# A change to a kernel

A Trainium2 kernel in raw Bass. Each change is traced through the code before it is run; then its result is given, and at the end why.

## The inputs

The reference program's inputs, by name, type and shape:

~~~text
L0_attn_x: float32 [2, 2048, 256]
L0_attn_Wq1: float32 [256, 256]
L0_attn_Wq2: float32 [256, 256]
L0_attn_Wk1: float32 [256, 256]
L0_attn_Wk2: float32 [256, 256]
L0_attn_Wv: float32 [256, 512]
L0_attn_Wo: float32 [512, 256]
L0_attn_lq1: float32 [16, 16]
L0_attn_lk1: float32 [16, 16]
L0_attn_lq2: float32 [16, 16]
L0_attn_lk2: float32 [16, 16]
L0_ffn_w1_w: float32 [1024, 256]
L0_ffn_w1_s: float32 [1024]
L0_ffn_w2_w: float32 [1024, 256]
L0_ffn_w2_s: float32 [1024]
L0_ffn_h1_w: float32 [1024, 1024]
L0_ffn_h1_s: float32 [1024]
L0_ffn_h2_w: float32 [1024, 1024]
L0_ffn_h2_s: float32 [1024]
L0_ffn_w3_w: float32 [256, 1024]
L0_ffn_w3_s: float32 [256]
~~~

## The kernel

This version passes the check below. Parts that the changes do not touch are left out, as marked.

~~~python
import math
from contextlib import ExitStack
import concourse.bass as bass
from concourse import mybir
F32 = mybir.dt.float32
F32R = mybir.dt.float32r
BF16 = mybir.dt.bfloat16
I32 = mybir.dt.int32
ACT = mybir.ActivationFunctionType
ALU = mybir.AluOpType
AXIS = mybir.AxisListType
BATCH, SEQ, EMBED = 2, 2048, 256
HEADS, HEAD_DIM = 16, 16
VALUE_DIM = 2 * HEAD_DIM
HIDDEN = 1024
TOKENS = BATCH * SEQ
PARTS = 128
TILE = 512
SUBS = TILE // PARTS
TILES = TOKENS // TILE
BLOCKS = TOKENS // PARTS
EC = EMBED // PARTS
# ... lines 23 to 34 left out
HALF_ROWS = 64
ONES_ROW = 32
KINDS = ("q1", "q2", "k1", "k2")
CHUNK = HIDDEN
FFN_CHUNKS = {"w1t": (0, 2), "w2t": (2, 4), "h1t": (4, 12), "h2t": (12, 20), "w3t": (20, 22)}
CHUNKS = 22
EARLY_CHUNKS = 7
LAYERS = 2 * HC
SAFE_BOUND = 30.0
BOUND_MARGIN = 1.02
def ffn_views(whole):
    views = {name: whole[:, a:b, :] for name, (a, b) in FFN_CHUNKS.items()}
    views["w3t"] = views["w3t"].rearrange("p a (c e) -> p (a c) e", e=EMBED)
    return views
def layer_kernel(nc, x, xt, wqk, wv, wo, lq1, lk1, lq2, lk2, ffn, scales, s3, out):
    qk_raw = nc.dram_tensor("qk_raw", (2, EMBED, 2, TOKENS), F32, kind="Internal").ap()
    values = nc.dram_tensor("values", (HEADS, PARTS, BLOCKS, VALUE_DIM), F32, kind="Internal").ap()
    shift = nc.dram_tensor("shift", (SHIFT_ROWS, HEADS, 2, TOKENS), F32, kind="Internal").ap()
    ones = nc.dram_tensor("ones", (HALF_ROWS - SCORE_ROWS, TOKENS), F32, kind="Internal").ap()
    diffs = nc.dram_tensor("diffs", (BLOCKS, PARTS, HEADS, VALUE_DIM), F32, kind="Internal").ap()
    with ExitStack() as ctx:
        def sb(name, shape, dt=F32):
            return ctx.enter_context(nc.sbuf_tensor(name, shape, dt))
# ... lines 58 to 64 stand in the diff
        )
        for n, name in enumerate(("s1", "s2", "hs1", "hs2")):
            keep[name] = keep["scales"][:, n, :]
        finish = ctx.enter_context(Room(nc, "finish"))
        sems, finish_credits = finish_sems(finish)
        max_sems, max_credits = maximum_sems(finish)
        attn_sems, attn_credits = attention_sems(finish)
        with ExitStack() as weights:
            whole = weights.enter_context(nc.sbuf_tensor("ffn_r", [PARTS, CHUNKS, CHUNK], F32R))
            rounded = ffn_views(whole)
            early = early_buffers(nc)
            with Room(nc, "heads") as room:
                heads = first_head_buffers(room)
                project_phase(nc, keep, whole, heads, xt, wqk, wv, (lq1, lk1, lq2, lk2), ffn, (scales, s3),
                              qk_raw, values, shift, ones, finish_credits + max_credits + attn_credits)
                more_head_buffers(room, heads)
                maximum_phase(nc, keep, max_sems, heads, qk_raw, shift, ones)
                attention_phase(nc, keep, attn_sems, heads, early, qk_raw, shift, ones, values, ffn, whole, x, wo, diffs)
            finish_phase(nc, keep, sems, "split", True, rounded, early, attn_sems["stored"], x, wo, diffs, out)
        whole_w = sb("ffn_f", [PARTS, CHUNKS, CHUNK])
        load_weights_phase(nc, keep, ffn, whole_w)
        finish_phase(nc, keep, sems, "full", False, ffn_views(whole_w), None, attn_sems["stored"], x, wo, diffs, out)
class Room:
    def __init__(self, nc, phase):
        self.nc, self.phase, self.ctx = nc, phase, ExitStack()
    def __enter__(self):
        return self
    def __exit__(self, *a):
        return self.ctx.__exit__(*a)
    def sb(self, name, shape, dt=F32):
        return self.ctx.enter_context(self.nc.sbuf_tensor(f"{self.phase}_{name}", shape, dt))
    def twins(self, name, shape):
        with self.nc.sbuf_tensor(f"{self.phase}_{name}_raw", shape, F32) as raw:
            pass
        return raw, self.sb(name, shape, F32R)
    def ps(self, name, shape):
        return self.ctx.enter_context(self.nc.psum_tensor(f"{self.phase}_{name}", shape, F32))
    def sem(self, name):
# ... lines 103 to 108 stand in the diff
def project_phase(nc, keep, rounded, heads, xt_in, wqk_in, wv_in, lam_in, ffn, ffn_s, qk_raw, values, shift, ones, later_credits):
    scales, s3 = ffn_s
    M_TILES = len(KINDS) * EC
    BANKS = 4
    COPIES = 6
    STAGES = 2
    PASSES = [(0, 0), (1, 0), (0, 1)]
    LAST = TILES - 1
    q0, k0, v0, spare = heads["q_raw"][0], heads["k_raw"][0], heads["v"][0], heads["spare"]
    with Room(nc, "proj") as room:
        wqk_raw, wqk_low = room.twins("wqk_low", [PARTS, len(KINDS), EC, EMBED])
        wqk = [room.sb("wqk_high", [PARTS, len(KINDS), EC, EMBED], F32R), wqk_low]
        wv_raw, wv_low = room.twins("wv_low", [PARTS, EC * HEADS, VALUE_DIM])
        wv = [room.sb("wv_high", [PARTS, EC * HEADS, VALUE_DIM], F32R), wv_low]
        wv_mean = room.sb("wv_mean", [PARTS, EC * HEADS])
        lam_sb = spare[:, :, :].bitcast(F32).rearrange("p n (m c) -> p (n m) c", m=2)
        lam_sum = room.sb("lam_sum", [PARTS, 2, HEADS])
        lam_exp = room.sb("lam_exp", [PARTS, 2, HEADS])
        row_sums = room.sb("row_sums", [PARTS, 2, 2])
        xt_twins = [room.twins(f"xt{u}_low", [PARTS, EC, TILE]) for u in range(2)]
        xt_raw = [raw for raw, _ in xt_twins]
        xt = [[room.sb(f"xt{u}_high", [PARTS, EC, TILE], F32R), low] for u, (_, low) in enumerate(xt_twins)]
        copies = [room.sb(f"copies{n}", [PARTS, TILE]) for n in range(COPIES)]
        biggest = room.sb("biggest", [PARTS, 2, M_TILES // 2, TILES])
        big_col = room.sb("big_col", [PARTS, 2])
        big_all = room.sb("big_all", [PARTS, 2])
        v_sb = [room.sb(f"v{u}", [PARTS, HEADS, SUBS, VALUE_DIM]) for u in range(2)]
        stage = [room.sb(f"stage{n}", [PARTS, CHUNK]) for n in range(STAGES)]
        ident = keep["ident"]
        qk_ps = [room.ps(f"qk_ps{n}", [PARTS, TILE]) for n in range(BANKS)]
        v_ps = [room.ps(f"v_ps{s}", [PARTS, HEADS, VALUE_DIM]) for s in range(SUBS)]
        wqk_loaded = [room.sem(f"wqk_loaded{n}") for n in range(len(KINDS))]
        wv_loaded = room.sem("wv_loaded")
        lam_loaded = room.sem("lam_loaded")
# ... lines 143 to 148 stand in the diff
        preset_stored = room.sem("preset_stored")
        rows_set = room.sem("rows_set")
        ones_done = room.sem("ones_done")
        row_vec = room.sem("row_vec")
        wqk_high_done = room.sem("wqk_high_done")
        wqk_ready = room.sem("wqk_ready")
        wv_centred = room.sem("wv_centred")
        wv_high_done = room.sem("wv_high_done")
        wv_ready = room.sem("wv_ready")
        lam_ready = room.sem("lam_ready")
        exp_done = room.sem("exp_done")
        lam_done = room.sem("lam_done")
        xt_high = room.sem("xt_high")
        xt_ready = room.sem("xt_ready")
        w_rounded = room.sem("w_rounded")
        compared = room.sem("compared")
        qk_projected = room.sem("qk_projected")
        qk_copied = room.sem("qk_copied")
        qk_measured = room.sem("qk_measured")
        copy_stored = [room.sem(f"copy_stored{n}") for n in range(COPIES)]
        v_projected = room.sem("v_projected")
        v_copied = room.sem("v_copied")
        v0_copied = room.sem("v0_copied")
        v_stored = [room.sem(f"v_stored{u}") for u in range(2)]
# ... lines 173 to 177 left out
        def value_tile(t, m):
            s = m - (M_TILES - SUBS) if t == 0 else m
# ... lines 180 to 188 left out
        def _(sp):
# ... lines 190 to 205 left out
            for t in range(TILES):
                for m in range(M_TILES):
                    n = M_TILES * t + m
                    kind, c = divmod(m, EC)
                    if m == 1 and 1 <= t < LAST:
                        sp.wait_ge(qk_projected, M_TILES * t)
                        sp.wait_ge(v_projected, SUBS * t)
                        load_x(t + 1)
                    sp.wait_ge(qk_copied, n + 1)
# ... lines 215 to 231 left out
            for u in range(2):
                sp.wait_ge(v_stored[u], 16 * (TILES // 2))
            for n in range(M_TILES * TILES, M_TILES * TILES + COPIES):
                sp.wait_ge(copy_stored[n % COPIES], copy_free(n))
        @block.gpsimd
        def _(pool):
            for a, value in enumerate((1.0, 0.0)):
                pool.memset(v_sb[a][:, 0:HEADS // 2, :, :], value).then_inc(preset_set, 1)
            pool.memset(ident[:, :], 0.0).then_inc(ident_done, 1)
            pool.wait_ge(ident_done, 1)
            pool.affine_select(out=ident[:, :], in_=ident[:, :], compare_op=ALU.not_equal, fill=1.0, base=0,
# ... lines 243 to 254 left out
            for t in range(TILES):
# ... lines 256 to 260 left out
        def _(act):
# ... lines 262 to 273 left out
            for t in range(TILES):
                for m in range(M_TILES):
                    n = M_TILES * t + m
# ... lines 277 to 280 left out
                    nc.scalar.copy(copies[n % COPIES][:, :], qk_ps[n % BANKS][:, :]).then_inc(qk_copied, 1)
# ... lines 282 to 295 left out
                    if (t, m) == (0, M_TILES - 1):
# ... lines 297 to 299 left out
        def _(dve):
            def low_x(t):
                dve.wait_ge(xt_high, t + 1)
                nc.vector.tensor_tensor(xt[t % 2][1][:, :, :], xt_raw[t % 2][:, :, :], xt[t % 2][0][:, :, :].bitcast(F32), ALU.subtract).then_inc(xt_ready, 1)
            def low_w(n):
                dve.wait_ge(wqk_high_done, n + 1)
                nc.vector.tensor_tensor(wqk[1][:, n, :, :], wqk_raw[:, n, :, :], wqk[0][:, n, :, :].bitcast(F32), ALU.subtract).then_inc(wqk_ready, 1)
            def compare(k):
                dve.wait_ge(w_rounded, k + 1)
                nc.vector.scalar_tensor_tensor(stage[k % STAGES][:, :], rounded[:, k, :].bitcast(F32), 1.0, stage[k % STAGES][:, :],
                                               ALU.mult, ALU.not_equal, accum_out=keep["counts"][:, k:k + 1]).then_inc(compared, 1)
            def lam_products():
                dve.wait_ge(lam_loaded, 16 * 4)
                for n in range(2):
                    nc.vector.tensor_tensor(lam_sb[:, 2 * n, :], lam_sb[:, 2 * n, :], lam_sb[:, 2 * n + 1, :], ALU.mult).then_inc(lam_ready, 1)
                dve.wait_ge(lam_ready, 2)
                for n in range(2):
                    nc.vector.tensor_reduce(lam_sum[:, n, :], lam_sb[:, 2 * n, :].rearrange("p (h d) -> p h d", h=HEADS), AXIS.X, ALU.add).then_inc(lam_ready, 1)
            def mark_rows():
                dve.wait_ge(ident_done, 2)
                by_half = ident[:, :].rearrange("p (s r) -> p s r", s=2)
                for which, places in enumerate((QUERY_PLACES, KEY_PLACES)):
                    nc.vector.tensor_reduce(row_sums[:, which, :], by_half[:, :, place_rows(0, places.index(1))], AXIS.X, ALU.add).then_inc(row_vec, 1)
# ... lines 323 to 328 stand in the diff
            dve.wait_ge(wv_loaded, 16)
            nc.vector.tensor_reduce(wv_mean[:, :], wv_raw[:, :, :], AXIS.X, ALU.add).then_inc(wv_centred, 1)
            dve.wait_ge(wv_centred, 1)
            nc.vector.scalar_tensor_tensor(wv_raw[:, :, :], wv_mean[:, :].unsqueeze(2).to_broadcast([PARTS, EC * HEADS, VALUE_DIM]),
                                           -1.0 / VALUE_DIM, wv_raw[:, :, :], ALU.mult, ALU.add).then_inc(wv_centred, 1)
            dve.wait_ge(wv_high_done, 1)
            nc.vector.tensor_tensor(wv[1][:, :, :], wv_raw[:, :, :], wv[0][:, :, :].bitcast(F32), ALU.subtract).then_inc(wv_ready, 1)
            for t in range(TILES):
                for m in range(M_TILES):
                    n = M_TILES * t + m
                    which = m // EC // 2
                    dve.wait_ge(qk_copied, n + 1)
                    nc.vector.tensor_reduce(biggest[:, which, m % (M_TILES // 2), bass.ts(t, 1)], copies[n % COPIES][:, :], AXIS.X, ALU.max,
                                            apply_absolute_value=True).then_inc(qk_measured, 1)
                    if m == CHUNK_AT and t < EARLY_CHUNKS:
                        compare(t)
                    if t == 0 and m == 5:
                        lam_products()
                    if t == 0 and m == 6:
                        mark_rows()
                    if t == 1 and m == 0:
                        dve.wait_ge(exp_done, 1)
                        nc.vector.scalar_tensor_tensor(keep["neg_lam"][:, :], lam_exp[:, 1, :], -LAM_INIT, lam_exp[:, 0, :], ALU.add, ALU.subtract)
                        dve.wait_ge(row_vec, 4)
                    if m in CUT_AT and t > 0:
                        name = CUT_AT[m]
                        first = 0 if name == "q" else 2 * EC
                        for kind in range(2):
                            made = M_TILES * (t - 1) + first + kind * EC
                            dve.wait_ge(copy_stored[made % COPIES], copy_free(made + COPIES))
                        i = 2 * (t - 1) + (name == "k")
                        cut_piece(nc, dve, heads[f"{name}_raw"][0][:, bass.ts(t - 1, TILE)], heads[name][0][:, bass.ts(t - 1, TILE)], spare[:, 0, :],
                                  keep["low_rows"][:, (name == "k"):(name == "k") + 1], cut_high, i, cut_done)
                    if m == X_AT + 1 and t < LAST:
                        low_x(t + 1)
            dve.wait_ge(qk_measured, TILES * M_TILES)
            nc.vector.tensor_reduce(big_col[:, 0:2], biggest[:, :, :, :].rearrange("p w m t -> p w (m t)"), AXIS.X, ALU.max).then_inc(big_ready, 1)
            dve.wait_ge(big_reduced, 1)
            bound = keep["bound"]
            nc.vector.tensor_tensor(bound[:, 0:1], big_all[:, 0:1], big_all[:, 1:2], ALU.mult).then_inc(flag_steps, 1)
            dve.wait_ge(flag_steps, 1)
            nc.vector.tensor_scalar(bound[:, 1:2], bound[:, 0:1], HEAD_DIM * BOUND_MARGIN, None, ALU.mult).then_inc(flag_steps, 1)
            dve.wait_ge(flag_steps, 2)
            nc.vector.tensor_scalar(keep["exact"][:, :], bound[:, 1:2], SAFE_BOUND / SCALE, None, ALU.is_gt).then_inc(flag_steps, 1)
            nc.vector.scalar_tensor_tensor(keep["safe_row"][:, :], bound[:, 1:2], SAFE_BOUND / SCALE, keep["shift_row"][:, :], ALU.is_le, ALU.mult).then_inc(flag_steps, 1)
            dve.wait_ge(flag_steps, 4)
# ... lines 375 to 380 stand in the diff
                    n = M_TILES * t + m
                    kind, o = divmod(m, EC)
                    if t == 0 and o == 0:
                        pe.wait_ge(wqk_ready, kind + 1)
                    if n >= BANKS:
                        pe.wait_ge(qk_copied, n - BANKS + 1)
                    for c in range(EC):
                        for i, (a, b) in enumerate(PASSES):
                            last = nc.tensor.matmul(qk_ps[n % BANKS][:, :], wqk[a][:, kind, c, o * PARTS:(o + 1) * PARTS], xt[t % 2][b][:, c, :],
                                                    start=(c == 0 and i == 0), stop=(c == EC - 1 and i == len(PASSES) - 1))
                    last.then_inc(qk_projected, 1)
                    s = value_tile(t, m)
                    if s is not None:
                        if t == 0:
                            pe.wait_ge(wv_ready, 1)
                        else:
                            pe.wait_ge(v_copied, SUBS * (t - 1) + s + 1)
                        for c in range(EC):
                            for i, (a, b) in enumerate(PASSES):
# ... lines 400 to 405 stand in the diff
    nc.vector.scalar_tensor_tensor(stack, high.bitcast(F32), low_rows, raw, ALU.mult, ALU.add).then_inc(made, 1)
    dve.wait_ge(made, i + 1)
QUERY_PLACES = (0, 0, 1)
KEY_PLACES = (0, 1, 0)
PIECE = TILE
PIECES = TOKENS // PIECE
STACK_DMAS = 2 * 4
def place_rows(s, place):
    return slice(s * HALF_ROWS + place, s * HALF_ROWS + SCORE_ROWS, len(QUERY_PLACES))
def load_stacks(dma, q, k, qk_raw, ones, sem, head, query_ones, cols):
    for which, stack in enumerate((q, k)):
        for s in range(2):
            rows = qk_raw[which, bass.ts(head, HEAD_DIM), s, cols]
            dma(stack[s * HALF_ROWS:s * HALF_ROWS + SCORE_ROWS, cols],
                rows.unsqueeze(1).to_broadcast([HEAD_DIM, len(QUERY_PLACES), rows.shape[1]])).then_inc(sem, 16)
            row = s * HALF_ROWS + (query_ones, SCORE_ROWS)[which]
            dma(stack[row:(s + 1) * HALF_ROWS, cols], ones[0:(s + 1) * HALF_ROWS - row, cols]).then_inc(sem, 16)
def first_head_buffers(room):
    heads = dict(
        q_raw=[], q=[], k_raw=[], k=[], v=[],
        spare=room.sb("spare", [PARTS, 2, PIECE], F32R),
    )
    more_head_buffers(room, heads)
    return heads
# ... lines 430 to 441 left out
MAX_BANKS = 4
# ... lines 443 to 449 left out
def maximum_phase(nc, keep, sems, heads, qk_raw, shift, ones):
    CHUNKS = MAX_CHUNKS
    NCH = len(CHUNKS)
    BANKS = MAX_BANKS
    CUTS = MAX_CUTS
# ... lines 455 to 460 left out
    with Room(nc, "max") as room:
# ... lines 462 to 467 left out
        s_ps = [room.ps(f"s_ps{n}", [PARTS, TILE]) for n in range(BANKS)]
# ... lines 469 to 471 left out
        def _(pool):
# ... lines 473 to 482 left out
        def _(sp):
# ... lines 484 to 499 left out
        def _(pe):
            exact = pe.value_load(keep["exact"][0:1, 0:1])
            with pe.If(exact != 0):
                pe.wait_ge(const_done, 4)
                with pe.Fori(0, HEADS) as h:
                    pe.wait_ge(halved, HALVINGS * h + HALVINGS)
                    for b in range(BATCH):
                        n = h * BATCH + b
                        for m, (qb, s, c) in enumerate(CHUNKS):
                            cols = min(TILE, (qb + 1) * PARTS - c * TILE)
                            bank = s_ps[m % BANKS]
# ... lines 511 to 513 left out
                            last = nc.tensor.matmul(bank[:, 0:cols], q_sb[rows, b * SEQ + qb * PARTS:b * SEQ + (qb + 1) * PARTS],
                                                    k_sb[rows, b * SEQ + c * TILE:b * SEQ + c * TILE + cols], start=True, stop=not on_diagonal)
                            if on_diagonal:
                                last = nc.tensor.matmul(bank[:, cols - PARTS:cols], ident_b[:, :], future[:, :], start=False, stop=True)
# ... lines 518 to 520 left out
                        nc.tensor.transpose(t_ps[:, :], row_max[:, :], keep["ident"][:, :]).then_inc(transposed, 1)
        @block.vector
        def _(dve):
            exact = dve.value_load(keep["exact"][0:1, 0:1])
            with dve.If(exact != 0):
                nc.vector.memset(chunk_max[:, :, :, :], LOWEST).then_inc(reduced, 1)
                dve.wait_ge(reduced, 1)
                with dve.Fori(0, HEADS) as h:
                    dve.wait_ge(loaded, 16 * STACK_DMAS * h + 16 * STACK_DMAS)
                    for i in range(2 * PIECES):
                        which, piece = divmod(i, PIECES)
                        stack = (q_sb, k_sb)[which][:, bass.ts(piece, PIECE)]
                        raw = raws[which][:, bass.ts(piece, PIECE)]
                        high = heads["spare"][:, 0, :]
                        nc.vector.tensor_copy(high, raw).then_inc(halved, 1)
                        dve.wait_ge(halved, HALVINGS * h + 2 * i + 1)
                        nc.vector.scalar_tensor_tensor(stack, high.bitcast(F32), keep["low_rows"][:, which:which + 1], raw, ALU.mult, ALU.add).then_inc(halved, 1)
                        dve.wait_ge(halved, HALVINGS * h + 2 * i + 2)
                    for b in range(BATCH):
                        n = h * BATCH + b
                        for m, (qb, s, c) in enumerate(CHUNKS):
                            cols = min(TILE, (qb + 1) * PARTS - c * TILE)
                            dve.wait_ge(scored, 1 + n * NCH + m + 1)
                            nc.vector.tensor_reduce(chunk_max[:, s, qb, c:c + 1], s_ps[m % BANKS][:, 0:cols], AXIS.X, ALU.max).then_inc(bank_free, 1)
                        dve.wait_ge(bank_free, BANKS + n * NCH + NCH)
                        dve.wait_ge(transposed, n + 1)
                        nc.vector.tensor_reduce(row_max[:, :].rearrange("p (s q) -> p s q", s=2), chunk_max[:, :, :, :], AXIS.X, ALU.max).then_inc(row_ready, 1)
                        dve.wait_ge(transposed, n + 2)
                        dve.wait_ge(stored, STORES * n + STORES)
                        nc.vector.tensor_scalar(neg[:, :], t_ps[:, :], -1.0, None, ALU.mult).then_inc(cut, 1)
                        dve.wait_ge(cut, CUTS * n + CUTS + 1)
                        nc.vector.tensor_copy(neg_parts[:, 0, :], neg[:, :]).then_inc(cut, 1)
                        dve.wait_ge(cut, CUTS * n + CUTS + 2)
# ... lines 554 to 560 stand in the diff
            return [room.sb(f"{name}{k}", shape, F32R) for k in range(2)]
        early = dict(normed_t=split("normed_t", [PARTS, VC * PARTS]), heads=room.sb("heads", [PARTS, SUBS, HEADS * VALUE_DIM]),
                     mid=room.sb("mid", [PARTS, SUBS, EMBED]), xt=split("xt", [PARTS, EC, TILE]))
        early["wo_raw"], low = room.twins("wo_low", [PARTS, VC, EMBED])
        early["wo"] = [room.sb("wo_high", [PARTS, VC, EMBED], F32R), low]
        for name in ("head_root", "head_quotient", "head_rstd"):
            early[name] = room.sb(name, [PARTS, SUBS * HEADS])
# ... lines 568 to 578 stand in the diff
             "shift_ready", "shift_added", "cut_high", "cut_done", "w_loaded", "w_rounded", "compared", "wide_ready", "wide_reduced",
             "head_squared", "head_summed", "x_in", "wo_in", "heads_in", "heads_whole", "early_wo_high", "early_wo_low", "early_var_ready", "early_root_ready",
             "early_vec", "early_normed", "early_turned", "early_high", "early_low", "early_projected", "early_added", "early_mid_vec", "early_mid_var_ready",
             "early_mid_root_ready", "early_mid_ready", "half_set")}
    sems["values_loaded"] = [room.sem(f"attn_values_loaded{u}") for u in range(2)]
    sems["stacks_loaded"] = [[room.sem(f"attn_stacks_loaded{u}{b}") for b in range(BATCH)] for u in range(2)]
    credits = [(sems["probs_free"], PROBS), (sems["sums_bank_free"], 2), (sems["turned"], 1), (sems["stored"], 16 * BATCH)]
    return sems, credits
def attention_phase(nc, keep, sems, heads, early, qk_raw, shift, ones, values, ffn, rounded, x, wo, diffs):
    SINGLE_AT = (1, 1, 1, 11)
    PAIR_AT = (2, 6, 7, 10)
    STEPS = []
    for t in range(QUERY_TILES):
        order = [(j,) for j in range(SUBS * t + 1)]
        order.insert(SINGLE_AT[t], (SUBS * t + 2,))
        order.insert(PAIR_AT[t], (SUBS * t + 1, SUBS * t + 3))
        STEPS += [(t, blocks) for blocks in order]
    END = [max(k for k, (t, _) in enumerate(STEPS) if t == tile) for tile in range(QUERY_TILES)]
    UNITS = []
    for k, (t, blocks) in enumerate(STEPS):
        UNITS += [(k, [0, 1])] if blocks[0] == SUBS * t + SUBS // 2 else [(k, [0]), (k, [1])]
    NU = len(UNITS)
    LAST_UNIT = [max(n for n, (step, _) in enumerate(UNITS) if step == k) for k in range(len(STEPS))]
# ... lines 602 to 606 left out
    SLOTS = 3
    D = VALUE_DIM
# ... lines 609 to 619 left out
    CORNERS = [[place for j, _, _, place in laid(k) if j >= SUBS * STEPS[k][0]] for k in range(len(STEPS))]
    with Room(nc, "attn") as room:
# ... lines 622 to 633 left out
        s_ps = [room.ps(f"s_ps{n}", [PARTS, 2, TILE]) for n in range(SLOTS)]
        sums_ps = [room.ps(f"sums_ps{n}", [PARTS, TILE]) for n in range(2)]
# ... lines 636 to 654 left out
        CUTS = len(CUT_ORDER)
# ... lines 656 to 665 left out
        def _(sp):
# ... lines 667 to 690 left out
        def _(pool):
            pool.memset(half[:, :], 0.5).then_inc(half_set, 1)
            for h in range(HEADS):
                for k in range(NS):
# ... lines 695 to 709 left out
                    if h == LAST and k == MID_AT:
                        pool.wait_ge(early_mid_var_ready, 1)
                        pool.tensor_tensor(early["norm"]["root"][:, :], early["norm"]["var"][:, :], half[:, :].to_broadcast([PARTS, SUBS]), ALU.pow).then_inc(early_mid_root_ready, 1)
        @block.scalar
        def _(act):
            for h in range(HEADS):
                for n, (k, batches) in enumerate(UNITS):
# ... lines 717 to 722 left out
                    side_by_side = s_ps[(NU * h + n) % SLOTS][:, :, 0:len(batches) * width].rearrange("p s (b n) -> p s b n", n=width)
                    nc.scalar.activation(weights, side_by_side, ACT.Exp, scale=SCALE).then_inc(exp_done, 1)
        @block.tensor
        def _(pe):
            def scores(h, u, r, first, n):
# ... lines 728 to 739 left out
                for i, b in enumerate(batches):
                    for j, off, width, place in laid(k):
                        col = i * (TILE - start) + place - start
                        for s in range(2):
                            rows = slice(s * HALF_ROWS, s * HALF_ROWS + STACK_ROWS)
                            last = nc.tensor.matmul(s_ps[(NU * h + n) % SLOTS][:, s, col:col + width],
# ... lines 746 to 748 left out
            def weigh(h, u, k):
                t, blocks = STEPS[k]
                sums = sums_ps[t % 2]
# ... lines 752 to 765 left out
            def turn(h, t):
                pe.wait_ge(sums_copied, NT * h + t + 1)
                for i in range(SUBS):
                    last = nc.tensor.transpose(sums_ps[t % 2][:, i * PARTS:(i + 1) * PARTS], sums_sb[:, i * PARTS:(i + 1) * PARTS], keep["ident"][:, :])
                last.then_inc(turned, 1)
            def turn_heads(s):
# ... lines 772 to 776 left out
                for c in range(VC):
                    last = nc.tensor.transpose(sums_ps[1 - s // 2][:, c * PARTS:(c + 1) * PARTS], early["heads"][:, s, c * PARTS:(c + 1) * PARTS], keep["ident"][:, :])
                last.then_inc(early_turned, 1)
            def project(s):
# ... lines 781 to 783 left out
                for c in range(VC):
                    for i, (a, b) in enumerate(EARLY_PASSES):
                        last = nc.tensor.matmul(sums_ps[1 - s // 2][:, 0:EMBED], early["normed_t"][a][:, c * PARTS:(c + 1) * PARTS], early["wo"][b][:, c, :],
                                                start=(c == 0 and i == 0), stop=(c == VC - 1 and i == len(EARLY_PASSES) - 1))
                last.then_inc(early_projected, 1)
            def turn_mid(c):
# ... lines 790 to 793 left out
                    pe.wait_ge(early_low, SUBS + c)
                for s in range(SUBS):
                    last = nc.tensor.transpose(sums_ps[0][:, s * PARTS:(s + 1) * PARTS], early["mid"][:, s, c * PARTS:(c + 1) * PARTS], keep["ident"][:, :])
                last.then_inc(early_turned, 1)
            def use(h, u, first, k):
                if k < 0:
                    if first:
                        return
                    h, u, k = h - 1, 1 - u, k + NS
                weigh(h, u, k)
                if k - TURN_LAG in END:
                    turn(h, END.index(k - TURN_LAG))
                elif k - TURN_LAG + NS in END and not first:
                    turn(h - 1, END.index(k - TURN_LAG + NS))
                if h == LAST:
                    for what, n in EARLY.get(k, []):
                        {"turn": turn_heads, "project": project, "mid": turn_mid}[what](n)
            def head(h, u, r, first, last):
                for k in range(NS):
                    for n, (step, _) in enumerate(UNITS):
                        if step == k:
                            scores(h, u, r, first, n)
                    use(h, u, first, k - LAG)
                if last:
# ... lines 818 to 823 stand in the diff
            def add_shift(t):
                for s in range(2):
                    rows = slice(s * HALF_ROWS + ONES_ROW, (s + 1) * HALF_ROWS)
                    both = q_sb[0][rows, :].rearrange("p (b n) -> p b n", b=BATCH)[:, :, bass.ts(t, TILE)]
                    nc.vector.tensor_scalar(both, both.bitcast(F32), keep["shift_add"][rows, 0:1], None, ALU.add).then_inc(shift_added, 1)
            def finish_query_rows():
                nc.vector.scalar_tensor_tensor(keep["query_rows"][:, :], keep["safe_row"][:, :], -1.0, keep["shift_add"][:, :], ALU.mult, ALU.add).then_inc(shift_ready, 1)
                dve.wait_ge(shift_ready, 1)
                nc.vector.tensor_tensor(keep["query_rows"][:, :], keep["query_rows"][:, :], keep["low_rows"][:, 0:1], ALU.add).then_inc(shift_ready, 1)
                dve.wait_ge(shift_ready, 2)
            def cut_stacks(h, u, b):
                dmas = STACK_DMAS + (2 if b == 0 else 0)
                dve.wait_ge(stacks_loaded[u][b], 16 * dmas * ((h + 1) // 2))
                for i in range(b * EARLY_CUTS, (b + 1) * EARLY_CUTS):
                    name, piece = CUT_ORDER[i]
                    low_rows = keep["query_rows"][:, 0:1] if name == "q" else keep["low_rows"][:, 1:2]
                    cut_piece(nc, dve, heads[f"{name}_raw"][u][:, bass.ts(piece, PIECE)], heads[name][u][:, bass.ts(piece, PIECE)], spare[:, 0, :], low_rows, cut_high, TAIL + CUTS * (h - 1) + i, cut_done)
            def round_half(n):
                k, cols = half_chunk(n)
                dve.wait_ge(w_loaded, 16 * n + 16)
                nc.vector.tensor_copy(rounded[:, k, cols], stage).then_inc(w_rounded, 1)
                dve.wait_ge(w_rounded, n + 1)
                nc.vector.scalar_tensor_tensor(stage, rounded[:, k, cols].bitcast(F32), 1.0, stage, ALU.mult, ALU.not_equal,
                                               accum_out=keep["counts"][:, EARLY_CHUNKS + n:EARLY_CHUNKS + n + 1]).then_inc(compared, 1)
# ... lines 848 to 853 left out
            def copy_sums(h, t):
# ... lines 855 to 857 left out
                nc.vector.tensor_copy(sums_sb[:, :], sums_ps[t % 2][:, :]).then_inc(sums_copied, 1)
            def take_turned(h, t):
                n = NT * h + t
                dve.wait_ge(turned, n + 2)
                nc.vector.tensor_copy(raw[:, :, :, :].rearrange("p k s d -> p (k s d)"), sums_ps[t % 2][:, :]).then_inc(sums_bank_free, 1)
            def finish_tile(h, t):
# ... lines 864 to 874 left out
                nc.vector.scalar_tensor_tensor(rows[:, :, 0:D - 1], raw[:, :, 1, 0:D - 1], keep["neg_lam"][:, bass.ts(h, 1)], raw[:, :, 0, 0:D - 1], ALU.mult, ALU.add).then_inc(vec, 1)
# ... lines 876 to 902 left out
            def early_rstd():
                root, quotient = early["head_root"], early["head_quotient"]
                dve.wait_ge(early_root_ready, 1)
                nc.vector.reciprocal(quotient[:, :], root[:, :]).then_inc(early_vec, 1)
                dve.wait_ge(early_vec, 1)
                nc.vector.tensor_tensor(quotient[:, :], quotient[:, :], head_var[:, :], ALU.mult).then_inc(early_vec, 1)
                dve.wait_ge(early_vec, 2)
                nc.vector.tensor_tensor(quotient[:, :], quotient[:, :], root[:, :], ALU.add).then_inc(early_vec, 1)
                dve.wait_ge(early_vec, 3)
                nc.vector.reciprocal(early["head_rstd"][:, :], quotient[:, :]).then_inc(early_vec, 1)
# ... lines 913 to 915 left out
            def early_norm(s):
                rows = early["heads"][:, s, :].rearrange("p (h d) -> p h d", d=D)
                rstd = early["head_rstd"][:, s * HEADS:(s + 1) * HEADS].unsqueeze(2).to_broadcast([PARTS, HEADS, D])
                nc.vector.scalar_tensor_tensor(rows, rows, 2.0 * (1.0 - LAM_INIT), rstd, ALU.mult, ALU.mult).then_inc(early_normed, 1)
            def early_split(n, high, low):
                bank = sums_ps[1 - n // 2 if n < SUBS else 0]
                dve.wait_ge(early_turned, n + 1)
                nc.vector.tensor_copy(high, bank[:, :]).then_inc(early_high, 1)
                dve.wait_ge(early_high, n + 1)
                nc.vector.tensor_tensor(low, bank[:, :], high.bitcast(F32), ALU.subtract).then_inc(early_low, 1)
            def early_heads(s):
                early_split(s, early["normed_t"][0][:, :], early["normed_t"][1][:, :])
            def early_add(s):
# ... lines 929 to 931 left out
                nc.vector.tensor_tensor(early["mid"][:, s, :], sums_ps[1 - s // 2][:, 0:EMBED], early["mid"][:, s, :], ALU.add).then_inc(early_added, 1)
            def early_mid_stats():
                bufs = early["norm"]
                dve.wait_ge(early_added, SUBS)
                for s in range(SUBS):
                    nc.vector.bn_stats(bufs["stats"][:, s, :], early["mid"][:, s, :]).then_inc(early_mid_vec, 1)
                dve.wait_ge(early_mid_vec, SUBS)
                for s in range(SUBS):
                    nc.vector.bn_aggr(bufs["mean_var"][:, s, :], bufs["stats"][:, s, :]).then_inc(early_mid_vec, 1)
                dve.wait_ge(early_mid_vec, 2 * SUBS)
                nc.vector.tensor_scalar(bufs["var"][:, :], bufs["mean_var"][:, :, 1], LN_EPS, None, ALU.add).then_inc(early_mid_var_ready, 1)
            def early_mid_norm():
                bufs = early["norm"]
                quotient, root = bufs["quotient"], bufs["root"]
                v0 = 2 * SUBS
                dve.wait_ge(early_mid_root_ready, 1)
                nc.vector.reciprocal(quotient[:, :], root[:, :]).then_inc(early_mid_vec, 1)
                dve.wait_ge(early_mid_vec, v0 + 1)
                nc.vector.tensor_tensor(quotient[:, :], quotient[:, :], bufs["var"][:, :], ALU.mult).then_inc(early_mid_vec, 1)
                dve.wait_ge(early_mid_vec, v0 + 2)
                nc.vector.tensor_tensor(quotient[:, :], quotient[:, :], root[:, :], ALU.add).then_inc(early_mid_vec, 1)
                dve.wait_ge(early_mid_vec, v0 + 3)
                nc.vector.tensor_scalar(quotient[:, :], quotient[:, :], 0.5, None, ALU.mult).then_inc(early_mid_vec, 1)
                dve.wait_ge(early_mid_vec, v0 + 4)
                nc.vector.reciprocal(bufs["rstd"][:, :], quotient[:, :]).then_inc(early_mid_vec, 1)
                dve.wait_ge(early_mid_vec, v0 + 5)
                for s in range(SUBS):
                    nc.vector.tensor_scalar(early["mid"][:, s, :], early["mid"][:, s, :], bufs["mean_var"][:, s, 0:1], bufs["rstd"][:, s:s + 1],
# ... lines 960 to 995 left out
            for i, name in enumerate(("q", "k")):
                cut_piece(nc, dve, heads[f"{name}_raw"][0][:, bass.ts(TILES - 1, TILE)], heads[name][0][:, bass.ts(TILES - 1, TILE)], spare[:, 0, :],
# ... lines 998 to 1014 left out
def load_weights_phase(nc, keep, ffn, whole):
    with Room(nc, "wide") as room:
# ... lines 1017 to 1019 left out
        def _(sp):
            wide = sp.value_load(keep["wide"][0:1, 0:1])
            with sp.If(wide != 0):
                for k in range(CHUNKS):
                    sp.dma_start(whole[:, k, :], ffn[k]).then_inc(loaded, 16)
                sp.wait_ge(loaded, 16 * CHUNKS)
def finish_sems(room):
# ... lines 1027 to 1041 left out
    norm_sems = {which: dict(
        vec=room.sem(f"{which}_vec"), aggr_begun=room.sem(f"{which}_aggr_begun"), var_ready=room.sem(f"{which}_var_ready"),
        root_ready=room.sem(f"{which}_root_ready"), ready=room.sem(f"{which}_ready"),
    ) for which in ("mid", "y")}
# ... lines 1046 to 1064 left out
def finish_phase(nc, keep, sems, phase, split, weights, early, diffs_stored, x, wo, diffs, out):
# ... lines 1066 to 1068 left out
    D = VALUE_DIM
    HALF = SUBS // 2
    CUTS = 2 if split else 1
    part_type = F32R if split else F32
    PASSES = [(0, 0), (1, 0), (0, 1)] if split else [(0, 0)]
    with Room(nc, phase) as room:
        if early:
            room.sb("early", [PARTS, EARLY_COLUMNS])
# ... lines 1077 to 1085 left out
        whole = [room.sb(f"whole{n}", [PARTS, TILE]) for n in range(2 * CUTS - 2)]
# ... lines 1087 to 1100 left out
        LAST = TILES - 1
        def all_tiles(eng, begin, tile, end):
            wide = eng.value_load(keep["wide"][0:1, 0:1])
            with eng.If(wide == 0 if split else wide != 0):
# ... lines 1105 to 1109 left out
                else:
                    with eng.Fori(0, (TILES - 2) // 2) as i:
# ... lines 1112 to 1116 left out
        def _(sp):
# ... lines 1118 to 1141 left out
            def end():
                store(LAST)
                sp.wait_ge(stored, 16 + 16 * TILES)
# ... lines 1145 to 1147 left out
        def _(pool):
# ... lines 1149 to 1159 left out
        def _(pe):
            ident = keep["ident"]
            def turn_heads(n, s):
# ... lines 1163 to 1167 left out
                for c in range(VC):
                    last = nc.tensor.transpose(turn_ps[s % 2][:, c * PARTS:(c + 1) * PARTS], heads_sb[:, s, c * PARTS:(c + 1) * PARTS], ident[:, :])
# ... lines 1170 to 1179 left out
            def turn_mid(n, u):
                pe.wait_ge(norm_sems["mid"]["ready"], SUBS * n + SUBS)
                for c in range(EC):
                    for s in range(SUBS):
                        last = nc.tensor.transpose(turn_ps[c][:, s * PARTS:(s + 1) * PARTS], mid[u][:, s, c * PARTS:(c + 1) * PARTS], ident[:, :])
# ... lines 1185 to 1198 left out
            def tile(t, u, r, prior, more):
                pe.wait_ge(xt_ready, EC * t + 2 * EC)
                for m in range(HC):
# ... lines 1202 to 1206 left out
                    for w, bank in zip(("w1t", "w2t"), pair):
                        for c in range(EC):
                            for k in range(CUTS):
                                last = nc.tensor.matmul(bank[:, :], weights[w][:, c, m * PARTS:(m + 1) * PARTS], xt[k][:, c, :],
# ... lines 1211 to 1244 left out
        def _(act):
# ... lines 1246 to 1248 left out
            def norm_root_of(which, n):
                act.wait_ge(norm_sems[which]["var_ready"], n + 1)
                nc.scalar.activation(norm_bufs[which]["root"][:, :], norm_bufs[which]["var"][:, :], ACT.Sqrt).then_inc(norm_sems[which]["root_ready"], 1)
# ... lines 1252 to 1274 left out
            def tile(t, u, r, prior, more):
                for m in range(HC + 1):
# ... lines 1277 to 1282 left out
                    if m > 0 and split:
                        act.wait_ge(gated, n)
                        nc.scalar.copy(hid_a[0][:, m - 1, :], whole[(m - 1) % 2][:, :]).then_inc(gated_high, 1)
                for layer, (hid, s) in enumerate([(hid_b, "hs1"), (hid_a, "hs2")]):
                    for m in range(HC):
# ... lines 1288 to 1294 left out
                        gelu = whole[m % 2][:, :] if split else hid[0][:, m, :]
                        nc.scalar.activation(gelu, hid_ps[m % 4][:, :], ACT.Gelu, scale=keep[s][:, m:m + 1]).then_inc(gelu_done, 1)
                        if split:
                            act.wait_ge(gelu_done, LAYERS * t + LAYERS + n + 1)
                            nc.scalar.copy(hid[0][:, m, :], whole[m % 2][:, :]).then_inc(hid_high, 1)
# ... lines 1300 to 1313 left out
        def _(dve):
# ... lines 1315 to 1321 left out
            def norm_heads(n):
# ... lines 1323 to 1332 left out
                for s in range(SUBS):
                    heads = heads_sb[:, s, :].rearrange("p (h d) -> p h d", d=D)
                    rstd = head_rstd[:, s * HEADS:(s + 1) * HEADS].unsqueeze(2).to_broadcast([PARTS, HEADS, D])
                    nc.vector.scalar_tensor_tensor(heads, heads, 2.0 * (1.0 - LAM_INIT), rstd, ALU.mult, ALU.mult).then_inc(normed_ready, 1)
# ... lines 1337 to 1339 left out
            def norm_stats(which, n, rows):
                bufs, sems = norm_bufs[which], norm_sems[which]
                v0 = (2 * SUBS + 5) * n
                for s in range(SUBS):
                    nc.vector.bn_stats(bufs["stats"][:, s, :], rows[:, s, :]).then_inc(sems["vec"], 1)
                dve.wait_ge(sems["vec"], v0 + SUBS)
                dve.sem_inc(sems["aggr_begun"], 1)
                for s in range(SUBS):
                    nc.vector.bn_aggr(bufs["mean_var"][:, s, :], bufs["stats"][:, s, :]).then_inc(sems["vec"], 1)
                dve.wait_ge(sems["vec"], v0 + 2 * SUBS)
                nc.vector.tensor_scalar(bufs["var"][:, :], bufs["mean_var"][:, :, 1], LN_EPS, None, ALU.add).then_inc(sems["var_ready"], 1)
            def norm_apply(which, n, rows):
                bufs, sems = norm_bufs[which], norm_sems[which]
                v0 = (2 * SUBS + 5) * n + 2 * SUBS
                quotient, root = bufs["quotient"], bufs["root"]
                dve.wait_ge(sems["root_ready"], n + 1)
                nc.vector.reciprocal(quotient[:, :], root[:, :]).then_inc(sems["vec"], 1)
                dve.wait_ge(sems["vec"], v0 + 1)
                nc.vector.tensor_tensor(quotient[:, :], quotient[:, :], bufs["var"][:, :], ALU.mult).then_inc(sems["vec"], 1)
                dve.wait_ge(sems["vec"], v0 + 2)
                nc.vector.tensor_tensor(quotient[:, :], quotient[:, :], root[:, :], ALU.add).then_inc(sems["vec"], 1)
                dve.wait_ge(sems["vec"], v0 + 3)
                nc.vector.tensor_scalar(quotient[:, :], quotient[:, :], 0.5, None, ALU.mult).then_inc(sems["vec"], 1)
                dve.wait_ge(sems["vec"], v0 + 4)
                nc.vector.reciprocal(bufs["rstd"][:, :], quotient[:, :]).then_inc(sems["vec"], 1)
                dve.wait_ge(sems["vec"], v0 + 5)
                for s in range(SUBS):
                    nc.vector.tensor_scalar(rows[:, s, :], rows[:, s, :], bufs["mean_var"][:, s, 0:1], bufs["rstd"][:, s:s + 1],
# ... lines 1368 to 1396 left out
            def tile(t, u, r, prior, more):
                for m in range(HC + 1):
                    n = HC * t + m
                    if m < HC:
# ... lines 1401 to 1406 left out
                        product = whole[m % 2][:, :] if split else hid_a[0][:, m, :]
                        nc.vector.scalar_tensor_tensor(product, hid_ps[2 * (m % 2) + 1][:, :], keep["s2"][:, m:m + 1], gate[m % 2][:, :],
                                                       ALU.mult, ALU.mult).then_inc(gated, 1)
                    if m > 0 and split:
                        dve.wait_ge(gated_high, n)
                        nc.vector.tensor_tensor(hid_a[1][:, m - 1, :], whole[(m - 1) % 2][:, :], hid_a[0][:, m - 1, :].bitcast(F32),
                                                ALU.subtract).then_inc(gated_low, 1)
                for layer, hid in enumerate((hid_b, hid_a)):
                    for m in range(HC):
                        if split:
                            dve.wait_ge(hid_high, LAYERS * t + HC * layer + m + 1)
                            nc.vector.tensor_tensor(hid[1][:, m, :], whole[m % 2][:, :], hid[0][:, m, :].bitcast(F32), ALU.subtract).then_inc(hid_low, 1)
# ... lines 1419 to 1448 left out
def kernel(**inputs):
# ... lines 1450 to 1458 left out
    laid = {
        "x": x,
        "xt": x.reshape(TILES, TILE, EC, PARTS).transpose(0, 3, 2, 1).reshape(TILES, PARTS, EC * TILE),
# ... lines 1462 to 1471 left out
    for name, a in laid.items():
# ... lines 1473 to 1479 left out
~~~

## The check

Each version is built for the chip and then run in the instruction-level simulator with its race detector on. The run must end, and the outputs must be finite and agree with the reference within bounds. A version can fail by a data race, a semaphore race, a deadlock, NaN or inf, wrong values, a read of memory that it has not written, or a refusal by the build. The simulator fills memory that was never written with NaN and refuses most reads of bytes that still belong to an earlier tile.

## Change 1, to the kernel above

~~~diff
--- before.py
+++ after.py
@@ -58,7 +58,7 @@
         keep = dict(
             scales=sb("scales", [PARTS, 4, HC]), counts=sb("counts", [PARTS, 2 * CHUNKS]), wide_col=sb("wide_col", [PARTS, 2]),
             s3=sb("s3", [PARTS, EMBED]),
-            ident=sb("ident", [PARTS, PARTS]), neg_lam=sb("neg_lam", [PARTS, HEADS]),
+            zeros=sb("zeros", [PARTS, PARTS], BF16), ident=sb("ident", [PARTS, PARTS]), neg_lam=sb("neg_lam", [PARTS, HEADS]),
             bound=sb("bound", [PARTS, 2]), exact=sb("exact", [PARTS, 1], I32), wide=sb("wide", [PARTS, 1], I32),
             low_rows=sb("low_rows", [PARTS, 2]), shift_row=sb("shift_row", [PARTS, 1]), safe_row=sb("safe_row", [PARTS, 1]),
             shift_add=sb("shift_add", [PARTS, 1]), query_rows=sb("query_rows", [PARTS, 1]),
@@ -103,6 +103,9 @@
         return self.ctx.enter_context(self.nc.semaphore(f"{self.phase}_{name}"))
     def block(self):
         return self.ctx.enter_context(self.nc.Block())
+def run_idle(nc, keep, bank, times):
+    for _ in range(times):
+        nc.tensor.matmul(bank[:, 0:PARTS], keep["zeros"][:, :], keep["zeros"][:, :], start=True, stop=True)
 def give_credits(eng, credits):
     for sem, n in credits:
         eng.sem_inc(sem, n)
@@ -143,6 +146,7 @@
         scales_loaded = room.sem("scales_loaded")
         x_loaded = [room.sem(f"x_loaded{u}") for u in range(2)]
         w_loaded = [room.sem(f"w_loaded{n}") for n in range(STAGES)]
+        zeros_set = room.sem("zeros_set")
         ident_done = room.sem("ident_done")
         preset_set = room.sem("preset_set")
         ones_stored = room.sem("ones_stored")
@@ -323,6 +327,7 @@
                 nc.vector.tensor_tensor(keep["shift_row"][:, :], by_half[:, 0, SCORE_ROWS:SCORE_ROWS + 1], by_half[:, 1, SCORE_ROWS:SCORE_ROWS + 1], ALU.add).then_inc(row_vec, 1)
                 dve.wait_ge(row_vec, 2)
                 nc.vector.scalar_tensor_tensor(keep["low_rows"][:, :], row_sums[:, :, 0], -1.0, row_sums[:, :, 1], ALU.mult, ALU.subtract).then_inc(row_vec, 1)
+            nc.vector.memset(keep["zeros"][:, :], 0.0).then_inc(zeros_set, 1)
             low_x(0)
             for n in range(len(KINDS)):
                 low_w(n)
@@ -375,6 +380,8 @@
             nc.vector.scalar_tensor_tensor(keep["shift_add"][:, :], bound[:, 1:2], -1.0, keep["safe_row"][:, :], ALU.mult, ALU.mult).then_inc(flag_steps, 1)
         @block.tensor
         def _(pe):
+            pe.wait_ge(zeros_set, 1)
+            run_idle(nc, keep, qk_ps[BANKS - 1], 60)
             for t in range(TILES):
                 pe.wait_ge(xt_ready, t + 1)
                 for m in range(M_TILES):
@@ -400,6 +407,8 @@
                                 last = nc.tensor.matmul(v_ps[s][:, :, :], xt[t % 2][b][:, c, s * PARTS:(s + 1) * PARTS], wv[a][:, c * HEADS:(c + 1) * HEADS, :],
                                                         start=(c == 0 and i == 0), stop=(c == EC - 1 and i == len(PASSES) - 1))
                         last.then_inc(v_projected, 1)
+            pe.wait_ge(qk_copied, M_TILES * TILES - BANKS + 1)
+            run_idle(nc, keep, qk_ps[0], 32)
 def cut_piece(nc, dve, raw, stack, high, low_rows, made_high, i, made):
     nc.vector.tensor_copy(high, raw).then_inc(made_high, 1)
     dve.wait_ge(made_high, i + 1)
@@ -554,7 +563,7 @@
                         nc.vector.tensor_tensor(neg_parts[:, 1, :], neg[:, :], neg_parts[:, 0, :].bitcast(F32), ALU.subtract).then_inc(cut, 1)
 PROBS = 4
 EARLY_PASSES = [(0, 0), (1, 0), (0, 1)]
-EARLY_COLUMNS = 8448
+EARLY_COLUMNS = 8432
 def early_buffers(nc):
     with Room(nc, "early") as room:
         def split(name, shape):
@@ -568,11 +577,12 @@
         early["norm"] = norm_buffers(room, "mid")
     return early
 def norm_buffers(room, which):
-    return dict(
-        stats=room.sb(f"{which}_stats", [PARTS, SUBS, 6]), mean_var=room.sb(f"{which}_mean_var", [PARTS, SUBS, 2]),
-        var=room.sb(f"{which}_var", [PARTS, SUBS]), root=room.sb(f"{which}_root", [PARTS, SUBS]),
-        quotient=room.sb(f"{which}_quotient", [PARTS, SUBS]), rstd=room.sb(f"{which}_rstd", [PARTS, SUBS]),
-    )
+    whole = room.sb(f"{which}_norm", [PARTS, 12 * SUBS])
+    ends = {"stats": (0, 6), "mean_var": (6, 8), "var": (8, 9), "root": (9, 10), "quotient": (10, 11), "rstd": (11, 12)}
+    bufs = {name: whole[:, a * SUBS:b * SUBS] for name, (a, b) in ends.items()}
+    for name in ("stats", "mean_var"):
+        bufs[name] = bufs[name].rearrange("p (s n) -> p s n", s=SUBS)
+    return bufs
 def attention_sems(room):
     sems = {name: room.sem(f"attn_{name}") for name in
             ("scored", "exp_done", "mask_begun", "masked", "probs_free", "sums_copied", "turned", "sums_bank_free", "vec", "diff_ready", "stored",
@@ -818,6 +828,8 @@
                     for k in range(NS - LAG, NS):
                         use(h, u, first, k)
                     turn(h, QUERY_TILES - 1)
+                    run_idle(nc, keep, s_ps[0][:, 0, :], 26)
+            run_idle(nc, keep, sums_ps[1], 12)
             all_heads(head)
         @block.vector
         def _(dve):
~~~

### Trace

1. The diff, in order.
 - `keep` gains `zeros`, [128,128] BF16, 256 bytes per partition.
 - `run_idle` is new. It issues `times` matmuls of `zeros` by `zeros` into `bank[:, 0:PARTS]`, with no increment.
 - `zeros_set` is a new semaphore of the project room.
 - The vector queue of the project phase gains a memset of `zeros`.
 - The tensor queue gains a wait on `zeros_set` and 60 idle matmuls into `qk_ps[3]`. At its end it gains a wait on `qk_copied` and 32 idle matmuls into `qk_ps[0]`.
 - `EARLY_COLUMNS` goes from 8448 to 8432.
 - `norm_buffers` makes one tensor of 48 columns and returns views.
 - In attention, 26 idle matmuls go to `s_ps[0][:, 0, :]` inside `if last:`, and 12 go to `sums_ps[1]` before `all_heads(head)`.

2. Is each idle matmul legal? Both operands are bf16 in SBUF with 128 partitions. The output is 128 fp32 columns, 512 bytes, inside one 2 KiB bank. `qk_ps[n]` and `sums_ps[1]` are [128,512]. `s_ps[0]` is [128,2,512], so `[:, 0, :]` is [128,512] and the further slice is 2-D. The output is fp32 in PSUM, which the tensor engine may write. Legal in all four places.

3. Who writes `zeros` before it is read? `nc.vector.memset(keep["zeros"][:, :], 0.0).then_inc(zeros_set, 1)` stands ahead of `low_x(0)`, so it does not sit behind the wait on `xt_high`. Its whole extent is written. The tensor queue first does `pe.wait_ge(zeros_set, 1)`, and one increment meets it. `zeros` lives in `keep`, outside every room, so the same bytes serve attention, and this queue has already waited for the write. No printed line writes it again. The memset has no input, so it is not the two-quadrant hang case. This closes both the NaN question and the first-wait deadlock.

4. First idle run, `qk_ps[3]`. Could scalar be reading it? Its first reader is the copy of n=3. `qk_projected` reaches 4 only after four real groups that follow the idles on the same queue. The Trainium skill's page "TensorE: Matmul & The Clock Gate" says matmuls start and complete in program order, so the idle writes have landed before that increment. The n=3 group opens with `start=(c == 0 and i == 0)`, which overwrites the zeros. Bits left by the idles are cleared there too.

5. Last idle run of the project phase. `M_TILES` is 4·2=8, `TILES` is 4096/512=8 and `BANKS` is 4. The wait is for 64−4+1=61. The users of `qk_ps[0]` are n=0, 4, ..., 60, and the last copy out of it, n=60, makes `qk_copied` 61. The value is exact. Copies 61 to 63 read banks 1, 2 and 3. Vector measures from `copies`, in SBUF, so no second reader of the bank appears. The increment needs `qk_projected`, whose last matmul was issued before this wait, so the printed lines show no cycle. Scalar alone increments `qk_copied` in the printed lines, so the wait has one meaning.

6. Can these 32 unsignalled writes overlap the next phase? The banks are released and reused by `s_ps` or `t_ps`. Printed readers there wait for `scored` or `transposed`, which later work on the same tensor queue increments. Completion in order puts the idle writes first, even without counting on the end of the block.

7. Idle run at the head of attention. By indentation, `run_idle(nc, keep, sums_ps[1], 12)` is outside `head`, so it runs once, before the heads. Does it leave harmful written bits in `sums_ps[1]`? It sets columns 0 to 127. Tile t=1 is the first user. The same bank later serves t=3 and the next head's t=1 after `turn` has put transposes in it, so its accumulation must already open over set bits. The flags inside `weigh` are left out, but this reuse demands that of them. Readers of the bank, `copy_sums` and `take_turned` among them, follow tensor increments.

8. Idle run at the end, `s_ps[0]`. Is an `ACT.Exp` still reading it? Steps per tile are 4t+3, that is 3, 7, 11 and 15, so `NS` is 36. Four steps have one unit, so `NU` is 72−4=68. For h=15, 68·15=1020 and 1020 mod 3 is 0, so the last user of slot 0 is n=66. The order for t=3 ends in block (12,), step 35, whose units are n=66 and n=67. `use(h, u, first, k)` runs to k=35 before the idles, and `weigh` for step 35 consumes the weights that unit 66's exponential wrote. Its wait lines are left out. Any ordering of that read covers completion of the activation, and with it the PSUM read, whether it goes through `exp_done` or `masked`. The 26 writes therefore follow the read. Earlier users of slot 0 belong to earlier units on the in-order scalar queue. `turn` and the early work use `sums_ps`, which are other banks.

9. `norm_buffers` by numbers, `SUBS`=4: stats 0:24, mean_var 24:32, var 32:36, root 36:40, quotient 40:44, rstd 44:48. The ranges are disjoint and their shapes are [128,24]→[128,4,6], [128,8]→[128,4,2] and four of [128,4], as before. Uses such as `[:, s, 0:1]`, `[:, :, 1]` and `[:, s:s + 1]` index views correctly. In attention Pool writes root columns 36:40 while vector owns the others, so no bytes become shared there.

10. Does 8432 still cover the early buffers? Taking VC=4, from 512 head columns: normed_t 1024, heads 2048, mid 1024, xt 2048, wo low and high 2048, three of 64 are 192. The sum is 8384. The old norm set, with 16-byte buffers padded to 32, is 24+8+4·8=64, giving 8448, the old constant. The new one is 48, giving 8432. The reserve matches to the byte and starts after `ffn_r` in both places. Within the early region the new norm bytes lie within the old padded span, so any aliasing with head buffers reaches no further than before.

11. Space. `zeros` adds 256 bytes. The compact norm set gives back 64 each time it is allocated. The total cannot be formed because many buffers are left out. The growth is small, though the trimming hints at a tight budget. One semaphore is added in a room that releases its own.

12. Weighing. No fault follows from the printed lines. The riskiest access is the idle write to `s_ps[0]` after the last head, closed by the flush `use(h, u, first, k)` through step 35. The project-end write is closed exactly by the wait for 61. The residue is an unseen space limit and the hidden waits of `weigh`. The forecast is that the version passes.

Verdict before the run: it passes the check (chance of passing: 87 in 100).

### Result

The version passed the check. It also gave the right result on a Trainium2 chip.

## Why change 1 passed

A near version failed with a data race:

~~~text
RaceCondition: Single-core race (core 0)
WRITE(early_mid_quotient) without proper synchronization with prior op WRITE(split_square0) which is Pool instruction #293, but this WRITE is only synchronized with Pool instructions through #292.
Prior Instruction I-17431 :  PL TensorTensor wait:S[finish_summed]>=9 out=[dt.float32@split_square0_set:[[512, 128], [1, 512]]] in=[dt.float32@early_heads_set:[[2048, 128], [1, 512]], dt.float32@early_heads_set:[[2048, 128], [1, 512]]] op=AluOpType.mult  update:S[finish_squared]++1
[cut]
~~~

From that version to this one:

~~~diff
--- before.py
+++ after.py
@@ -578,9 +578,10 @@
     return early
 def norm_buffers(room, which):
-    return dict(
-        stats=room.sb(f"{which}_stats", [PARTS, SUBS, 6]), mean_var=room.sb(f"{which}_mean_var", [PARTS, SUBS, 2]),
-        var=room.sb(f"{which}_var", [PARTS, SUBS]), root=room.sb(f"{which}_root", [PARTS, SUBS]),
-        quotient=room.sb(f"{which}_quotient", [PARTS, SUBS]), rstd=room.sb(f"{which}_rstd", [PARTS, SUBS]),
-    )
+    whole = room.sb(f"{which}_norm", [PARTS, 12 * SUBS])
+    ends = {"stats": (0, 6), "mean_var": (6, 8), "var": (8, 9), "root": (9, 10), "quotient": (10, 11), "rstd": (11, 12)}
+    bufs = {name: whole[:, a * SUBS:b * SUBS] for name, (a, b) in ends.items()}
+    for name in ("stats", "mean_var"):
+        bufs[name] = bufs[name].rearrange("p (s n) -> p s n", s=SUBS)
+    return bufs
 def attention_sems(room):
     sems = {name: room.sem(f"attn_{name}") for name in
~~~

The place that breaks most easily is the match between two separate space counts. `room.sb("early", [PARTS, EARLY_COLUMNS])` in the finish phase must cover everything that `early_buffers` laid out from the same start.

The other early buffers take 1024+2048+1024+2048+2048+192 = 8384 columns. `whole = room.sb(f"{which}_norm", [PARTS, 12 * SUBS])` adds 48, which makes 8432, exactly the new constant.

The near version kept the same constant with six separate tensors. If each 16-byte tensor is padded to 32 bytes, as the old 8448 implies, stats end at 8408, mean_var at 8416, var at 8424 and root at 8432. Quotient and rstd then lie outside the reserve, where the finish phase places its own buffers.

The message names exactly that pair: the write of `early_mid_quotient` against the Pool write of `split_square0`, with the writer synchronized only through Pool instruction #292, not #293. Which finish-phase line issues the quotient write is likely `norm_apply` working on the early buffers; its binding is not printed.

The deciding rule is that a reservation must cover the padded total. It comes from the code's constants, and the message confirms it.

The trace in hindsight. The forecast was right. Step 10 decided it: 8384 + 64 = 8448 before and 8384 + 48 = 8432 now, both of which recount correctly. 

The other counts hold as well: 61 for `qk_copied`, 36 steps, 68 units, and unit 66 as the last on slot 0. Step 12 ranked the write to `s_ps[0]` as the riskiest, while the near run shows the reserve to be the tighter place.

Steps 7 and 8 rested on the left-out lines of `weigh`, step 11 on an unseen space total, and step 10 on a padding unit inferred from the old constant. The pass settles the space total and, for the checker, the flags and the waits of `weigh`. The chip run gave the right result.

To carry over. When a hand-written column count reserves space for buffers that were allocated elsewhere, and a change shrinks it, add up those buffers with the allocator's padding of each small tensor and compare the sum with the constant.
